# Causal latent attention with rotary embedding, quantised feed-forward, and cycled GELU layers

A Trainium2 kernel in raw Bass, and a series of changes to it. Each change is traced through the code, then its result is given.

The kernel handles 16 heads as 8 pairs; each head has 20 units of two key tiles, so a pair takes 40 slots in which PE issues scores, value products and side work. Scores rotate through the three banks of `ST`, side work (rotary products, row-max pieces, row transposes, sums, outputs) rotates through the three banks of `WK`, and `OU` and `RS` accumulate values and row sums. A prologue of 45 entries (16 rotary products, 26 max pieces, 3 row transposes) prepares the first head, with weight scaling, the feed-forward part and the first `LAG` units of scores placed between its entries. PE, DVE, the scalar engine, Pool and the SP queue each run their own program, and counting semaphores order them. After the heads come normalisation and three cycles of GELU layers.

## The inputs

The reference program's inputs, by name, type and shape:

~~~text
L0_attn_x: float32 [1, 2048, 128]
L0_attn_wq: float32 [1024, 128]
L0_attn_w_kv_down: float32 [64, 128]
L0_attn_w_k_up: float32 [1024, 64]
L0_attn_w_v_up: float32 [1024, 64]
L0_attn_wo: float32 [128, 1024]
L0_ffn_weight: float32 [128, 128]
L0_ffn_ln_gamma: float32 [128]
L0_ffn_ln_beta: float32 [128]
L1_attn_q_weight: float32 [128, 16, 8]
L1_attn_v_weight: float32 [128, 16, 8]
L1_attn_out_w: float32 [128, 128]
L1_attn_out_b: float32 [128]
L1_ffn_cn_w1: float32 [128, 128]
L1_ffn_cn_b1: float32 [128]
L1_ffn_cn_w2: float32 [128, 64]
L1_ffn_cn_b2: float32 [64]
L1_ffn_cn_w3: float32 [64, 32]
L1_ffn_cn_b3: float32 [32]
L1_ffn_cn_w4: float32 [32, 1]
L1_ffn_cn_b4: float32 [1]
L1_ffn_gc_w1: float32 [128, 64]
L1_ffn_gc_b1: float32 [64]
L1_ffn_gc_w2: float32 [64, 32]
L1_ffn_gc_b2: float32 [32]
L1_ffn_gc_w3: float32 [32, 1]
L1_ffn_gc_b3: float32 [1]
L1_ffn_adaptive_range: float32 [1]
~~~

## The kernel

This version passes the check below. Parts that the changes do not touch are left out, as marked.

~~~python
from contextlib import ExitStack
import concourse.bass as bass
from concourse import mybir
F32 = mybir.dt.float32
BF16 = mybir.dt.bfloat16
F16 = mybir.dt.float16
I32 = mybir.dt.int32
ALU = mybir.AluOpType
ACT = mybir.ActivationFunctionType
AX = mybir.AxisListType
P = 128
S = 2048
D = 128
H = 16
HD = 64
L = 64
PAIRS = H // 2
CH = 512
NCH = S // CH
NT = S // P
UNITS = sum((4 * c + 4) // 2 for c in range(NCH))
LAG = 3
WORK_BANKS = 3
POOL_UNITS = (26, 28, 32, 34, 36)
HIGH_LAG = 3
PBUF = 4
RA_BUFS = 4
MSHIFT = 2048.0
SUM_SCALE = 32.0
TWIST_SIGNS = (1.0, -1.0, -1.0, 1.0)
NEG = -1.0e30
LN_EPS, FFN_EPS, EPS, QB = 1e-5, 1e-3, 1e-5, 128.0
CYCLES = 3
UNIT = [(c, k) for c in range(NCH) for k in range(0, 4 * c + 4, 2)]
CHUNK_END = {u: c for u, (c, k) in enumerate(UNIT) if k == 4 * c + 2}
PIECES = [(t, k, min(CH, (t + 1) * P - k)) for t in range(NT) for k in range(0, (t + 1) * P, CH)]
MAXES = len(PIECES)
PER_SLOT = 2
AHEAD = 13
ROPES = 4 * NCH
ROPE_FIRST = 5
SUM_LAG, OUT_LAG = 3, 4
SLOTS = 2 * UNITS
START = 5
CHUNK_MAXED = {max(p for p, (t, _, _) in enumerate(PIECES) if t // 4 == c): c for c in range(NCH)}
def works_of_slot(w, more):
    def pieces(w):
        e, p = divmod((w + AHEAD) * PER_SLOT, MAXES)
        return [(e, p + j) for j in range(PER_SLOT)] if e < 2 or more else []
# ... lines 50 to 62 left out
def plan(slots, first, more):
    n, uses = first, {}
    for w in slots:
        uses[w] = []
        for place in works_of_slot(w, more):
            uses[w].append([(*use, n + j) for j, use in enumerate(place)])
            n += len(place)
    return uses
def in_order(uses):
    return [use for w in uses for place in uses[w] for use in place]
PROLOGUE = [("rope", r) for r in range(ROPES)]
for _p in range(AHEAD * PER_SLOT):
    PROLOGUE += [("max", _p)] + ([("mrow", CHUNK_MAXED[_p])] if _p in CHUNK_MAXED else [])
POOL_LOWS = [{g - UNITS * e for g in POOL_UNITS if g // UNITS == e} for e in range(2)]
def pool_units(g):
    return g // SLOTS * len(POOL_UNITS) + sum(p < g % SLOTS for p in POOL_UNITS)
BODY = plan(range(START, SLOTS + START), 0, True)
LAST = plan(range(START, SLOTS + START), 0, False)
BEFORE = len(PROLOGUE) + len(in_order(plan(range(START), 0, True)))
FIRST = (len(in_order(BODY)) - BEFORE) % WORK_BANKS
PEELED = plan(range(START), FIRST + len(PROLOGUE), True)
FFN_AFTER = (13, 15, 17, 19)
SCORES_AFTER = 21
PIECES_BEFORE = (START + AHEAD) * PER_SLOT
ROWS_BEFORE = sum(kind == "mrow" for kind, *_ in PROLOGUE + in_order(PEELED))
def build(nc, x, wqT, wqpT, wkT, wkpT, wv, woT, mats, cols, rows, cosT, sinT, out):
    with ExitStack() as ctx:
        def sb(name, shape, dt=F32):
            return ctx.enter_context(nc.sbuf_tensor(name, shape, dt))
        def ps(name, shape):
            return ctx.enter_context(nc.psum_tensor(name, shape, F32))
        def sem(name):
            return ctx.enter_context(nc.semaphore(name))
        ST = ps("ST", [P, 3, CH])
        WK = ps("WK", [P, WORK_BANKS, CH])
        OU = ps("OU", [P, CH])
        RS = ps("RS", [P, CH])
        X = sb("X", [P, NT, D])
        XN = sb("XN", [P, NT, D])
        ACC = sb("ACC", [P, NT, D])
        XNT = sb("XNT", [P, S])
        XH = sb("XH", [P, S], F16)
        XL = sb("XL", [P, S], F16)
        LT = sb("LT", [P, S], F16)
        LS = sb("LS", [P, NT, 2, L], F16)
        COS = sb("COS", [P, S])
        SIN = sb("SIN", [P, S])
        WQH = sb("WQH", [P, 2, H * HD], F16)
        WQL = sb("WQL", [P, 2, H * HD], F16)
        WKH = sb("WKH", [P, 2, H * HD], F16)
        WKL = sb("WKL", [P, 2, H * HD], F16)
        GGH = sb("GGH", [P, H * D], F16)
        GGL = sb("GGL", [P, H * D], BF16)
        MA = sb("MA", [P, mats.shape[1]])
        CO = sb("CO", [P, cols.shape[1]])
        RW = sb("RW", [1, rows.shape[1]])
        QS = sb("QS", [P, 2, S], F16)
        QM = sb("QM", [HD + 1, 2, S], F16)
        KK = sb("KK", [P, 2, S], F16)
        KL = sb("KL", [HD + 1, 2, S], F16)
        SG = sb("SG", [P, 4, S], F16)
        PR = sb("PR", [P, PBUF, 2, CH])
        PL = sb("PL", [P, PBUF, 2, CH], F16)
        SUMS = sb("SUMS", [P, 2, 2, CH])
        SUMH = sb("SUMH", [P, 2, 2, CH], F16)
        SUML = sb("SUML", [P, 2, 2, CH], BF16)
        RL = sb("RL", [P, 2, 4])
        MP = sb("MP", [P, NT, 4])
        NM = sb("NM", [P, NT])
        MM = sb("MM", [P, 2, 4], F16)
        MT = sb("MT", [4, 2, P], F16)
        ST6 = sb("ST6", [P, NT, 6])
        MV = sb("MV", [P, NT, 2])
        SD = sb("SD", [P, NT])
        RD = sb("RD", [P, NT])
        RD2 = sb("RD2", [P, NT])
        AM = sb("AM", [P, 6])
        AMG = sb("AMG", [P, 6])
        EX = sb("EX", [P, 6])
        IV = sb("IV", [P, 6])
        SC = sb("SC", [P, 8])
        TC = sb("TC", [P, 16])
        ONE = sb("ONE", [P, 32], BF16)
        IDB = sb("IDB", [P, P], BF16)
        IDH = sb("IDH", [P, P], F16)
        MK = sb("MK", [P, 2, P], BF16)
        SEL = sb("SEL", [P, 1])
        SELB = sb("SELB", [P, 1], BF16)
        EPSC = sb("EPSC", [P, 2])
        WT = sb("WT", [P, 2 * D])
        M1 = sb("M1", [P, 2, D])
        RAW = PR[:, :, :, :].rearrange("p b j n -> p (b j n)")
        WQ = RAW[:, 0:2 * H * HD].rearrange("p (a n) -> p a n", a=2)
        WKU = RAW[:, 2 * H * HD:4 * H * HD].rearrange("p (a n) -> p a n", a=2)
        WV = SUMS[0:HD, :, :, :].rearrange("p b s n -> p (b s n)").rearrange("p (h a l) -> p h a l", h=H, a=2)
        WO = PL[0:HD, :, :, :].bitcast(F32).rearrange("p b j n -> p (b j n)").rearrange("p (h m) -> p h m", h=H)
        Z = XN
        ZT = XNT
        RA = XN[:, :, :].rearrange("p (b t) d -> p b (t d)", b=RA_BUFS)
        RB = XNT[:, :].rearrange("p (b j n) -> p b j n", b=2, j=2)
        RB0 = ACC[:, :, :].rearrange("p (b j t) d -> p b j (t d)", b=2, j=2)
        TW = SG[:, 0:2, :].bitcast(F32).rearrange("p a n -> p (a n)")
        H1 = PR[:, :, 0, :]
        H2 = PR[:, 0:2, 1, :]
        S0 = XN[:, :, :].rearrange("p (c t) d -> p c (t d)", c=NCH)
        H3 = PR[:, 2, 1, :]
        TH = PL[:, :, :, :].bitcast(F32).rearrange("p b j n -> p b (j n)")
        B4 = (ST[:, 0, :], ST[:, 1, :], ST[:, 2, :], WK[:, 2, :])
        LATS_BANKS = (OU, RS)
        GG_BANKS = (ST[:, 0, :], ST[:, 1, :], ST[:, 2, :], OU[:, :])
        ZT_BANKS = (RS[:, :], ST[:, 0, :], ST[:, 1, :], ST[:, 2, :])
        FFN_BANKS = (OU[:, :], RS[:, :], OU[:, :], RS[:, :])
        NB = (WK[:, 0, :], WK[:, 1, :], OU[:, :], RS[:, :])
        PH = PR[:, :, :, :].bitcast(BF16).rearrange("p b j (n two) -> p b j n two", two=2)[:, :, :, :, 1]
        def mat(n, rows_=P, cols_=D):
            return MA[0:rows_, n * D:n * D + cols_]
        (IDENT, WD2, W_FFN, MASK_QK, MASK_KQ, Q1, Q1T, V1, WO1T, BLK,
         CW1, CW2, CW3, CW4, GW1, GW2, GW3) = range(17)
        (C_B1, C_B2, C_B3, C_B4, G_B1, G_B2, G_B3, AR, SIGN, GAMMA, BETA) = range(11)
        x_in, w_in, m_in = sem("x_in"), sem("w_in"), sem("m_in")
        t_in, g_in = sem("t_in"), sem("g_in")
        dve = sem("dve_chain")
        pool = sem("pool_chain")
        var_ready, std_ready = sem("var_ready"), sem("std_ready")
# ... lines 187 to 221 left out
        def bank_of(n):
            return n % WORK_BANKS
        def scores_bank(w, j):
            return (2 * (w % SLOTS) + j - 2 * START) % (2 * SLOTS) % 3
# ... lines 226 to 235 left out
        def _(sp):
# ... lines 237 to 239 left out
            sp.dma_start(RW[:, :], rows).then_inc(m_in, 16)
            sp.dma_start(WQ[:, 0, :], wqT).then_inc(w_in, 16)
            sp.dma_start(WQ[:, 1, :], wqpT).then_inc(w_in, 16)
            for half in range(2):
                sp.dma_start(WKU[half * L:half * L + L, 0, :], wkT).then_inc(w_in, 16)
                sp.dma_start(WKU[half * L:half * L + L, 1, :], wkpT).then_inc(w_in, 16)
            sp.dma_start(COS[:, :], cosT).then_inc(t_in, 16)
            sp.dma_start(SIN[:, :], sinT).then_inc(t_in, 16)
# ... lines 248 to 250 left out
            def stack_q(slot, i, pair_):
                n = pair_ * (2 * NCH)
                q0 = slot * HD
                sp.wait_ge(high_ready, i * (2 * NCH) + (n + NCH))
                sp.wait_ge(low_ready, i * (2 * NCH) + (n + NCH))
                if pair_:
                    sp.wait_ge(scores_ready, 2 * (i * SLOTS + (slot + 1) * UNITS))
                sp.dma_start(QS[0:HD, slot, :], SG[q0:q0 + HD, 0, :]).then_inc(stacked[slot], 16)
                sp.dma_start(QS[HD:P, slot, :], SG[q0:q0 + HD, 1, :]).then_inc(stacked[slot], 16)
            def stack_k(slot, i, pair_):
# ... lines 261 to 263 left out
                sp.dma_start(KK[HD:P, slot, :], SG[q0:q0 + HD, 2, :]).then_inc(stacked[slot], 16)
                sp.dma_start(QM[0:HD, slot, :], SG[q0:q0 + HD, 0, :]).then_inc(stacked_low[slot], 16)
                sp.wait_ge(low_ready, i * (2 * NCH) + (n + 2 * NCH))
                sp.dma_start(KL[0:HD, slot, :], SG[q0:q0 + HD, 3, :]).then_inc(stacked_low[slot], 16)
            def mrow(i, e, c):
                sp.wait_ge(mt_copied, i * (2 * NCH) + e * NCH + c + 1)
                sp.dma_start(QM[HD:HD + 1, e % 2, c * CH:(c + 1) * CH], MT[:, c % 2, :]).then_inc(mrow_stacked[c % 2], 16)
            for slot in range(2):
                stack_q(slot, 0, 0)
# ... lines 273 to 276 left out
            def pair(i, more):
                for e, c in ((0, 3), (1, 0), (1, 1)):
                    mrow(i, e, c)
                if more:
                    stack_q(0, i, 1)
                mrow(i, 1, 2)
                if more:
                    stack_k(0, i, 1)
                for e, c in ((1, 3),) + (((2, 0), (2, 1)) if more else ()):
                    mrow(i, e, c)
                if more:
                    stack_q(1, i, 1)
                    stack_k(1, i, 1)
                    mrow(i, 2, 2)
# ... lines 291 to 310 left out
        def _(pe):
# ... lines 312 to 317 left out
            for c in range(NCH):
                pe.wait_ge(xn_ready, 4 * c + 4)
                tile_T(lambda t: XN[:, t, :], c, None, xnt_ready)
            pe.matmul(RS[:, 0:D], mat(V1), mat(Q1), start=True, stop=True).then_inc(m1_ready, 1)
            pe.wait_ge(wd_ready, 1)
            for c in range(NCH):
                pe.wait_ge(xt_copied, c + 1)
                pe.matmul(B4[c], WT[:, 0:P], XNT[:, c * CH:(c + 1) * CH], start=True, stop=True).then_inc(latt_ready, 1)
            pe.wait_ge(m1_copied, 1)
            pe.matmul(RS[:, 0:D], M1[:, 0, :], mat(WO1T), start=True, stop=True).then_inc(m1_ready, 1)
            def latent_by_token():
                pe.wait_ge(m1_copied, 3)
# ... lines 330 to 345 left out
            def ffn_transposes():
                pe.wait_ge(z_scaled, 1)
                pe.wait_ge(lats_used, 2)
                pe.wait_ge(latt_used, NCH)
                for c in range(NCH):
                    for t in range(4):
                        mm = pe.transpose(ZT_BANKS[c][:, t * P:(t + 1) * P], Z[:, 4 * c + t, :], mat(IDENT))
                    mm.then_inc(zt_ready, 1)
            def ffn(c):
                pe.wait_ge(wf_ready, 1)
                pe.wait_ge(gg_used, 4)
                pe.wait_ge(z_ready, 1)
                if c >= 2:
                    pe.wait_ge(acc_ready, c - 1)
                for t in range(4):
                    mm = pe.matmul(FFN_BANKS[c][:, t * P:(t + 1) * P],
                                   ZT[:, (4 * c + t) * P:(4 * c + t + 1) * P], WT[:, P:2 * P],
                                   start=True, stop=True, skip_group_check=True)
                mm.then_inc(ffn_ready, 1)
            def rope(r, n, pair_):
                kind, c, swapped = r // (2 * NCH), r // 2 % NCH, r % 2
                bank = WK[:, bank_of(n), :]
                cs = slice(c * CH, (c + 1) * CH)
                def w(t):
                    return t[:, swapped, 0:P] if isinstance(pair_, int) and pair_ == 0 else t[:, swapped, bass.ds(pair_ * P, P)]
                if kind == 0:
# ... lines 372 to 378 left out
            def max_piece(p, n, slot):
                t, k, w = PIECES[p]
                bank = WK[:, bank_of(n), 0:w]
                diagonal = k + w == (t + 1) * P
                mm = pe.matmul(bank, QS[:, slot, t * P:(t + 1) * P], KK[:, slot, k:k + w],
                               start=True, stop=not diagonal)
                if diagonal:
                    mm = pe.matmul(WK[:, bank_of(n), w - P:w], IDB[:, :], MK[:, 0, :], start=False, stop=True)
                mm.then_inc(max_ready, 1)
            def mrow(c, n, chunks):
                pe.wait_ge(mparts_ready, chunks + 1)
                pe.transpose(WK[:, bank_of(n), :].bitcast(F16)[0:4, 0:P], MM[:, c % 2, :], IDH[:, :])\
                    .then_inc(mrow_ready, 1)
            def scores(g, j, units):
                slot, (c, k0) = g // UNITS % 2, UNIT[g % UNITS]
                k, n = k0 + j, scores_bank(g - LAG, j)
                n0 = max(0, k - 4 * c) * P
                q = slice(c * CH + n0, (c + 1) * CH)
                diagonal = k >= 4 * c
                at = (2 * (g - LAG - START) + j) % (2 * SLOTS)
                back = 3 if at >= 3 else at - max(b for b in range(-3, 0) if (b + 2 * SLOTS) % 3 == n)
                if not isinstance(units, int) or 2 * g + j >= back:
                    pe.wait_ge(probs_ready, 2 * (units + g) + j + 1 - back)
                pe.matmul(ST[:, n, n0:CH], KK[:, slot, k * P:(k + 1) * P], QS[:, slot, q], start=True, stop=False)
                mm = pe.matmul(ST[:, n, n0:CH], KL[:, slot, k * P:(k + 1) * P], QM[:, slot, q],
                               start=False, stop=not diagonal)
                if diagonal:
                    mm = pe.matmul(ST[:, n, n0:n0 + P], IDB[:, :], MK[:, 1, :], start=False, stop=True)
                mm.then_inc(scores_ready, 1)
            def values(g, chunks):
# ... lines 409 to 422 left out
                for j in range(2):
                    row = 0 if c == 0 else 64 * j
                    for part, src in enumerate((PH, PL)):
                        mm = pe.matmul(RS[row + 32 * part:row + 32 * part + 32, n0[j]:CH], ONE[:, :],
                                       src[:, b, j, n0[j]:CH], start=(k0 == 0 and (j == 0 or c > 0)),
                                       stop=(k0 == 4 * c + 2), skip_group_check=True)
                mm.then_inc(unit_summed, 1)
            def sums(e, c, n):
                rows_ = HD if c == 0 else P
# ... lines 432 to 444 left out
            def pair(i, slots, more, before=None):
                units = i * SLOTS
                used = list(before or [])
                def work(kind, a, e, n):
                    if len(used) < WORK_BANKS:
                        was = in_order(BODY)[len(used) - WORK_BANKS:][0]
                        assert was[0] == "max" or was[:2] == ("sum", 0)
                        if was[0] == "sum":
                            pe.wait_ge(rl_ready, i * (2 * NCH) + 1)
                        pe.wait_ge(piece_done, i * (2 * MAXES) + PIECES_BEFORE)
                        pe.wait_ge(mt_copied, i * (2 * NCH) + ROWS_BEFORE)
                    else:
                        was, b, f = used[-WORK_BANKS][:3]
                        pe.wait_ge(*((rope_product, b + 1) if f is None else bank_read(was, b, f, i)))
                    used.append((kind, a, e))
                    if kind == "rope":
                        rope(a, n, i + 1)
                    elif kind == "mrow":
                        mrow(a, n, i * (2 * NCH) + e * NCH + a)
                    elif kind == "max":
                        if a == 0:
                            pe.wait_ge(stacked[e % 2], i * 64 + 64 * (e // 2 + 1))
                        max_piece(a, n, e % 2)
                    elif kind == "sum":
                        pe.wait_ge(sums_low, i * (2 * NCH) + e * NCH + a + 1)
                        sums(e, a, n)
                    else:
                        outs(e, a, n, i)
                for w, (first, second, last) in slots.items():
                    g = w + LAG
                    made = g < SLOTS or more
                    for use in first:
                        work(*use)
                    if made:
                        c, k0 = UNIT[g % UNITS]
                        if k0 == 0:
                            if c == 0:
                                pe.wait_ge(stacked_low[g // UNITS % 2], i * 32 + 32 * (g // SLOTS) + 32)
                            pe.wait_ge(mrow_stacked[c % 2], i * 64 + 32 * (g // UNITS) + 16 * (c // 2) + 16)
                        scores(g, 0, units)
                    for use in second:
                        work(*use)
                    if made:
                        scores(g, 1, units)
                    if w < SLOTS or more:
                        (e, u) = divmod(w, UNITS)
                        c, k0 = UNIT[u]
                        if u in POOL_LOWS[e % 2]:
                            pe.wait_ge(low_probs_pool, i * len(POOL_UNITS) + pool_units(w) + 1)
                        else:
                            pe.wait_ge(low_probs, i * (SLOTS - len(POOL_UNITS)) + w - pool_units(w) + 1)
                        values(w, i * (2 * NCH) + e * NCH + c)
                    for use in last:
                        work(*use)
            pe.wait_ge(const_ready, 1)
            for n, (kind, a) in enumerate(PROLOGUE):
                if n >= WORK_BANKS:
                    was, b = PROLOGUE[n - WORK_BANKS]
                    pe.wait_ge({"rope": rope_product, "max": piece_done, "mrow": mt_copied}[was], b + 1)
                if kind == "rope":
                    if n == 0:
# ... lines 506 to 510 left out
                    if a == NCH:
                        pe.wait_ge(m1_copied, 2)
                        pe.matmul(RS[:, 0:D], mat(Q1T), M1[:, 1, :], start=True, stop=True).then_inc(m1_ready, 1)
                    if a == 2 * NCH - 1:
                        latent_by_token()
                    if a == ROPES - 1:
                        ffn_transposes()
                        latent_to_model()
                elif kind == "max":
                    if a == 0:
                        pe.wait_ge(stacked[0], 64)
                    max_piece(a, n + FIRST, 0)
                    if a in FFN_AFTER:
                        ffn(FFN_AFTER.index(a))
                    if a == SCORES_AFTER:
                        pe.sem_inc(unit_summed, PBUF)
                        pe.wait_ge(stacked_low[0], 32)
                        pe.wait_ge(kl_ready, 1)
                    if SCORES_AFTER <= a < SCORES_AFTER + LAG:
                        g = a - SCORES_AFTER
                        c, k0 = UNIT[g]
                        if k0 == 0:
                            pe.wait_ge(mrow_stacked[c % 2], 16)
                        scores(g, 0, 0)
                        scores(g, 1, 0)
                else:
                    mrow(a, n + FIRST, a)
            pe.wait_ge(acc_ready, NCH)
            pair(0, PEELED, True, before=[(kind, a, 0) for kind, a in PROLOGUE])
            with pe.Fori(0, PAIRS - 1) as i:
                pair(i, BODY, True)
            pair(PAIRS - 1, LAST, False)
            pe.wait_ge(ou_copied, H * NCH)
            pe.wait_ge(rs_copied, H * NCH)
            pe.wait_ge(probs_ready, 2 * H * UNITS)
            pe.wait_ge(acc_ready, H * NCH + NCH)
            def layer_1(n):
                cs = slice(n % NCH * CH, (n % NCH + 1) * CH)
                if n < NCH:
                    pe.wait_ge(x1t_copied, n + 1)
                else:
# ... lines 552 to 584 left out
            def transposed(c):
                pe.wait_ge(x1n, 4 * c + 4)
                tile_T(lambda t: XN[:, t, :], c, None, x1t)
# ... lines 588 to 631 left out
        def _(v):
# ... lines 633 to 662 left out
            v.tensor_reduce(AM[:, 0:1], WQ[:, 0, :], AX.X, ALU.max, apply_absolute_value=True)
            v.tensor_reduce(AM[:, 2:3], WKU[:, 0, :], AX.X, ALU.max, apply_absolute_value=True).then_inc(am_ready, 1)
            v.wait_ge(std_ready, 2)
            v.reciprocal(RD2[:, :], SD[:, :]).then_inc(rd2_ready, 1)
# ... lines 667 to 679 left out
            v.wait_ge(m1_ready, 1)
            v.tensor_tensor(M1[:, 0, :], RS[:, 0:D], mat(BLK), ALU.mult).then_inc(m1_copied, 1)
            for c in range(NCH):
                cs = slice(c * CH, (c + 1) * CH)
# ... lines 684 to 693 left out
            v.wait_ge(m1_ready, 2)
            v.tensor_copy(M1[:, 1, :], RS[:, 0:D]).then_inc(m1_copied, 1)
            link(v.tensor_scalar(SC[:, 1:2], EX[:, 0:1], EX[:, 1:2], HD ** -0.5, ALU.mult, ALU.mult))
            v.tensor_scalar(SC[:, 0:1], SC[:, 1:2], EX[:, 2:3], None, ALU.mult)
            def z_part_1():
                v.wait_ge(zt_copied, NCH)
                v.tensor_reduce(AM[:, 0:1], ZT[:, :], AX.X, ALU.max, apply_absolute_value=True)\
                    .then_inc(zmax_ready, 1)
            def z_part_2():
                v.wait_ge(zmaxg_ready, 1)
                link(v.reciprocal(SC[:, 2:3], AMG[:, 0:1]))
                link(v.tensor_scalar(SC[:, 2:3], SC[:, 2:3], QB, None, ALU.mult))
                link(v.tensor_scalar(ZT[:, :], ZT[:, :], SC[:, 2:3], QB - EPS, ALU.mult, ALU.min))
                v.tensor_scalar(ZT[:, :], ZT[:, :], EPS - QB, None, ALU.max).then_inc(z_ready, 1)
            def other_weights():
                v.wait_ge(g_in, 48)
                v.tensor_reduce(AM[0:HD, 3:4], WV[:, :, 0, :], AX.XY, ALU.max, apply_absolute_value=True)
                v.tensor_reduce(AM[0:HD, 4:5], WO[:, :, :], AX.XY, ALU.max, apply_absolute_value=True)
                v.tensor_reduce(AM[:, 5:6], mat(W_FFN), AX.X, ALU.add, apply_absolute_value=True).then_inc(am_ready, 1)
            def scales():
                v.wait_ge(amg_ready, 3)
                link(powers_of_two(3, 5))
                v.tensor_scalar(SC[:, 6:7], IV[:, 3:4], IV[:, 4:5], None, ALU.mult).then_inc(gg_scale, 1)
                v.wait_ge(gg_scale, 1)
                link(v.tensor_scalar(SC[:, 7:8], IV[:, 1:2], 1.0 / SUM_SCALE, None, ALU.mult))
                v.tensor_scalar(SELB[:, :], SEL[:, :], SC[:, 6:7], SC[:, 7:8], ALU.mult, ALU.mult)
                link(v.tensor_scalar(SC[:, 3:4], AMG[:, 5:6], 1.0 / (D * D), None, ALU.mult))
                link(v.tensor_scalar(SC[:, 4:5], SC[:, 3:4], EPS, None, ALU.add))
                link(v.reciprocal(SC[:, 4:5], SC[:, 4:5]))
                link(v.tensor_scalar(WT[:, P:2 * P], mat(W_FFN), SC[:, 4:5], 1.0, ALU.mult, ALU.min))
                link(v.tensor_scalar(WT[:, P:2 * P], WT[:, P:2 * P], -1.0, 12582912.0, ALU.max, ALU.add))
                v.tensor_scalar(WT[:, P:2 * P], WT[:, P:2 * P], -12582912.0, None, ALU.add).then_inc(wf_ready, 1)
                link(v.tensor_scalar(SC[:, 5:6], AMG[:, 0:1], SC[:, 3:4], 1.0 / QB, ALU.mult, ALU.mult))
            def gg_lows():
                for q in range(4):
                    at = slice(q * CH, (q + 1) * CH)
                    v.wait_ge(gg_high, q + 1)
                    v.scalar_tensor_tensor(out=GGL[:, at], in0=GG_BANKS[q], scalar=SC[:, 6:7], in1=GGH[:, at],
                                           op0=ALU.mult, op1=ALU.subtract).then_inc(gg_used, 1)
            def add_ffn(c):
                if c == 0:
                    v.wait_ge(low_ready, 2 * NCH)
                v.wait_ge(ffn_ready, c + 1)
                v.scalar_tensor_tensor(out=ACC[:, 4 * c:4 * c + 4, :].rearrange("p t d -> p (t d)"),
                                       in0=FFN_BANKS[c], scalar=SC[:, 5:6],
                                       in1=X[:, 4 * c:4 * c + 4, :].rearrange("p t d -> p (t d)"),
                                       op0=ALU.mult, op1=ALU.add).then_inc(acc_ready, 1)
            v.wait_ge(t_in, 32)
            between = {2: z_part_2, 5: scales, 9: gg_lows}
            def max_of(p, n, h):
                t, k, w = PIECES[p]
                v.wait_ge(max_ready, h * MAXES + p + 1)
                v.tensor_reduce(MP[:, t, k // CH:k // CH + 1], WK[:, bank_of(n), 0:w], AX.X, ALU.max)\
                    .then_inc(piece_done, 1)
            def mneg(c, i, e):
                chunks = i * (2 * NCH) + e * NCH + c
                v.wait_ge(piece_done, (i * (2 * MAXES) + e * MAXES) + max(p for p, d in CHUNK_MAXED.items() if d == c) + 1)
                best = MP[:, 4 * c:4 * c + 4, 0]
                if c:
                    v.tensor_reduce(NM[:, 4 * c:4 * c + 4], MP[:, 4 * c:4 * c + 4, 0:c + 1], AX.X, ALU.max)\
                        .then_inc(mneg_ready, 1)
                    best = NM[:, 4 * c:4 * c + 4]
                    v.wait_ge(mneg_ready, i * (2 * NCH - 2) + e * (NCH - 1) + c)
                if not (isinstance(i, int) and i == 0 and e == 0 and c < 2):
                    v.wait_ge(mrow_ready, chunks - 1)
                v.tensor_scalar(MM[:, c % 2, :], best, -1.0 / MSHIFT, None, ALU.mult).then_inc(mparts_ready, 1)
            def mrow_copy(c, n, chunks):
                v.wait_ge(mrow_ready, chunks + 1)
                v.tensor_copy(MT[:, c % 2, :], WK[:, bank_of(n), :].bitcast(F16)[0:4, 0:P]).then_inc(mt_copied, 1)
            def low_of(g, units):
                c, k0 = UNIT[g % UNITS]
                b = g % PBUF
                v.wait_ge(probs_ready, 2 * (units + g + 1))
                if k0 < 4 * c:
                    last = v.tensor_tensor(PL[:, b, :, :], PR[:, b, :, :], PH[:, b, :, :], ALU.subtract)
                else:
                    for j in range(2):
                        n0 = (k0 + j - 4 * c) * P
                        last = v.tensor_tensor(PL[:, b, j, n0:CH], PR[:, b, j, n0:CH], PH[:, b, j, n0:CH],
                                               ALU.subtract)
                last.then_inc(low_probs, 1)
# ... lines 775 to 777 left out
            def add_out(c, n, chunks):
                v.wait_ge(out_ready, chunks + 1)
                v.wait_ge(rl_ready, chunks + 1)
                v.wait_ge(acc_ready, chunks + NCH)
                for t in range(4):
                    a = ACC[:, 4 * c + t, :]
                    last = v.scalar_tensor_tensor(out=a, in0=WK[:, bank_of(n), t * P:(t + 1) * P],
                                                  scalar=RL[:, c % 2, t:t + 1], in1=a,
                                                  op0=ALU.mult, op1=ALU.add)
                last.then_inc(acc_ready, 1)
            def works(uses, i):
                for kind, a, e, n in uses:
# ... lines 790 to 798 left out
                    elif kind == "mrow":
                        v.wait_ge(mrow_stacked[a % 2], i * 64 + 32 * e + 16 * (a // 2))
                        mrow_copy(a, n, chunks)
                    elif kind == "sum":
# ... lines 803 to 805 left out
            def stats(c):
                v.wait_ge(acc_ready, (H - 1) * NCH + c + 1 + NCH)
                for t in range(4 * c, 4 * c + 4):
                    last = v.bn_stats(ST6[:, t, :], ACC[:, t, :])
# ... lines 810 to 813 left out
            def pair(i, slots, more):
                for w, (first, second, last) in slots.items():
                    works(first, i)
                    works(second, i)
                    if (w + 1 < SLOTS or more) and (w + 1) % SLOTS not in POOL_UNITS:
                        low_of(w + 1, i * SLOTS)
                    works(last, i)
                    for kind, c, e, _ in first:
                        if kind == "out" and e == 1 and not more and c < NCH - 1:
                            stats(c)
            for n, (kind, a) in enumerate(PROLOGUE, FIRST):
                if kind == "rope":
                    k, c, swapped = a // 2, a // 2 % NCH, a % 2
                    v.wait_ge(rope_ready, a + 1)
                    if k >= 2 and swapped == 0:
                        v.wait_ge(low_ready, k - 1)
                    v.tensor_tensor(RB0[:, k % 2, swapped, :], WK[:, bank_of(n), :],
                                    (COS, SIN)[swapped][:, c * CH:(c + 1) * CH], ALU.mult)\
# ... lines 832 to 836 left out
                    if a == NCH + 1:
                        v.wait_ge(m1_ready, 3)
                        v.tensor_copy(M1[:, 0, :], RS[:, 0:D]).then_inc(m1_copied, 1)
                    if a == ROPES - 1:
                        other_weights()
                        z_part_1()
                    if a == 3 * NCH - 1:
                        for g in range(2):
                            v.wait_ge(lats_high, g + 1)
                            v.tensor_tensor(LS[:, 8 * g:8 * g + 8, 1, :],
                                            LATS_BANKS[g][:, :].rearrange("p (t l) -> p t l", l=L),
                                            LS[:, 8 * g:8 * g + 8, 0, :], ALU.subtract).then_inc(lats_used, 1)
                elif kind == "max":
                    max_of(a, n, 0)
                    if a in CHUNK_MAXED:
                        mneg(CHUNK_MAXED[a], 0, 0)
                    if a in between:
                        between[a]()
                    if a - 2 in FFN_AFTER:
                        add_ffn(FFN_AFTER.index(a - 2))
                else:
                    if a == 2:
                        v.wait_ge(mrow_stacked[0], 16)
                    mrow_copy(a, n, a)
            low_of(0, 0)
            pair(0, PEELED, True)
            with v.Fori(0, PAIRS - 1) as i:
                pair(i, BODY, True)
            pair(PAIRS - 1, LAST, False)
            stats(NCH - 1)
            v.wait_ge(x1_std, 1)
            link(v.reciprocal(RD[:, :], SD[:, :]))
            for t in range(NT):
                v.tensor_scalar(XN[:, t, :], ACC[:, t, :], MV[:, t, 0:1], RD[:, t:t + 1],
                                ALU.subtract, ALU.mult).then_inc(x1n, 1)
            link(v.tensor_scalar(TC[:, 10:11], CO[:, C_B4:C_B4 + 1], 0.5, None, ALU.mult))
            link(v.tensor_scalar(TC[:, 11:12], CO[:, G_B3:G_B3 + 1], 0.5, None, ALU.mult))
# ... lines 874 to 884 left out
            for cyc in range(CYCLES):
# ... lines 886 to 895 left out
                for c in range(NCH):
# ... lines 897 to 899 left out
                    if cyc < CYCLES - 1:
                        link(prod)
                        v.tensor_tensor(COS[:, cs], S0[:, c, :], TH[:, c, :], ALU.add).then_inc(cn_out, 1)
                    else:
                        prod.then_inc(cn_out, 1)
            for c in range(NCH):
                v.wait_ge(y_ready, c + 1)
                v.tensor_tensor(X[:, 4 * c:4 * c + 4, :].rearrange("p t d -> p (t d)"),
                                ACC[:, 4 * c:4 * c + 4, :].rearrange("p t d -> p (t d)"),
                                B4[c], ALU.add).then_inc(y_done, 1)
        @block.scalar
        def _(act):
# ... lines 912 to 920 left out
            for k, (raw, hi) in enumerate(((WQ, WQH), (WKU, WKH))):
                act.activation(hi[:, :, 0:P], raw[:, :, 0:P], ACT.Copy, scale=IV[:, 2 * k:2 * k + 1]).then_inc(w0_high, 1)
            for c in range(NCH):
                act.wait_ge(latt_ready, c + 1)
# ... lines 925 to 929 left out
            def probs(g, units):
                c, k0 = UNIT[g % UNITS]
                act.wait_ge(unit_summed, units + g + 1)
                for j in range(2):
                    n0 = max(0, k0 + j - 4 * c) * P
                    act.wait_ge(scores_ready, 2 * (units + g) + j + 1)
                    act.activation(PR[:, g % PBUF, j, n0:CH], ST[:, scores_bank(g - LAG, j), n0:CH], ACT.Exp,
                                   scale=SC[:, 0:1]).then_inc(probs_ready, 1)
            def copy_chunk(e, c, w, i):
                act.wait_ge(unit_summed, i * SLOTS + PBUF + w + 1)
                if not isinstance(i, int) or i > 0 or c >= 2:
                    act.wait_ge(acc_ready, i * (2 * NCH) + e * NCH + c - 1 + NCH)
                n = i * (2 * NCH) + e * NCH + c + 1
                act.activation(SUMS[:, c % 2, 0, :], OU[:, :], ACT.Copy, scale=1.0 / SUM_SCALE).then_inc(ou_copied, 1)
                act.activation(SUMS[:, c % 2, 1, :], RS[:, :], ACT.Copy).then_inc(rs_copied, 1)
                act.wait_ge(ou_copied, n)
                act.wait_ge(rs_copied, n)
# ... lines 947 to 951 left out
            def pair(i, slots, more):
                for w, (first, second, last) in slots.items():
                    k, odd = divmod(w - ROPE_FIRST - HIGH_LAG, 2)
                    if more and not odd and 0 <= k < 2 * NCH:
                        if k == 0:
                            for slot in range(2):
                                act.wait_ge(stacked[slot], i * 64 + 64)
                                act.wait_ge(stacked_low[slot], i * 32 + 32)
                        high(k, i * (2 * NCH) + 2 * NCH + k)
                    for kind, a, e, n in second:
                        if kind == "rope":
                            rope_copy(a, n, i)
                    if w + LAG < SLOTS or more:
                        probs(w + LAG, i * SLOTS)
                    e, u = divmod(w, UNITS)
                    if u in CHUNK_END and (w < SLOTS or more):
                        copy_chunk(e, CHUNK_END[u], w, i)
# ... lines 969 to 981 left out
            for k, (raw, hi) in enumerate(((WQ, WQH), (WKU, WKH))):
                act.wait_ge(w_scaled, k + 1)
                for j in range(2):
                    act.activation(hi[:, j, P:H * HD], raw[:, j, P:H * HD], ACT.Copy).then_inc(w_high, 1)
            act.wait_ge(gg_scale, 1)
            for q in range(4):
                act.wait_ge(gg_ready, q + 1)
                act.activation(GGH[:, q * CH:(q + 1) * CH], GG_BANKS[q], ACT.Copy, scale=SC[:, 6:7]).then_inc(gg_high, 1)
            act.wait_ge(w_low, 4)
            for g in range(LAG):
# ... lines 992 to 1003 left out
            def gelu(dst, bank, bias, ready):
                act.activation(dst, bank, ACT.Gelu, bias=CO[:, bias:bias + 1]).then_inc(ready, 1)
# ... lines 1006 to 1032 left out
        def _(pool):
            pool.memset(KL[HD:HD + 1, :, :], MSHIFT).then_inc(kl_ready, 1)
            pool.wait_ge(kl_ready, 1)
            pool.wait_ge(am_ready, 1)
            pool.partition_all_reduce(AMG[:, 0:3], AM[:, 0:3], P, bass.bass_isa.ReduceOp.max).then_inc(amg_ready, 1)
            pool.wait_ge(amg_ready, 1)
            pool.wait_ge(rd2_ready, 1)
# ... lines 1040 to 1043 left out
            def rotated(k):
                kind, c = divmod(k, NCH)
                return 2 * kind, slice(c * CH, (c + 1) * CH)
            def add(k, n):
                pool.wait_ge(rope_product, n * 2 + 2)
                pool.tensor_tensor(RB[:, k % 2, 0, :], RB[:, k % 2, 0, :], RB[:, k % 2, 1, :], ALU.add).then_inc(rope_summed, 1)
            def low(k, n, rb=RB):
                part, cs = rotated(k)
                pool.wait_ge(high_ready, n + 1)
                pool.tensor_tensor(SG[:, part + 1, cs], rb[:, k % 2, 0, :], SG[:, part, cs], ALU.subtract)\
                    .then_inc(low_ready, 1)
            for k in range(2 * NCH):
                low(k, k, RB0)
            def scale_weights(k):
                raw = (WQ, WKU)[k]
                pool.tensor_scalar(raw[:, :, P:H * HD], raw[:, :, P:H * HD], IV[:, 2 * k:2 * k + 1], None, ALU.mult)\
                    .then_inc(w_scaled, 1)
            pool.wait_ge(low_ready, 2 * NCH)
            pool.wait_ge(am_ready, 2)
            pool.partition_all_reduce(AMG[:, 3:5], AM[:, 3:5], P, bass.bass_isa.ReduceOp.max).then_inc(amg_ready, 1)
            pool.partition_all_reduce(AMG[:, 5:6], AM[:, 5:6], P, bass.bass_isa.ReduceOp.add).then_inc(amg_ready, 1)
            pool.wait_ge(amg_ready, 3)
            scale_weights(0)
            pool.wait_ge(w_scaled, 1)
            pool.wait_ge(zmax_ready, 1)
            pool.partition_all_reduce(AMG[:, 0:1], AM[:, 0:1], P, bass.bass_isa.ReduceOp.max)\
                .then_inc(zmaxg_ready, 1)
            pool.wait_ge(zmaxg_ready, 1)
            scale_weights(1)
            for k, (raw, hi, lo) in enumerate(((WQ, WQH, WQL), (WKU, WKH, WKL))):
                for j in range(2):
                    pool.wait_ge(w_high, 2 * k + j + 1)
                    pool.tensor_tensor(lo[:, j, P:H * HD], raw[:, j, P:H * HD], hi[:, j, P:H * HD], ALU.subtract)\
                        .then_inc(w_low, 1)
            def low_of(g, units):
                c, k0 = UNIT[g % UNITS]
                assert k0 < 4 * c
                pool.wait_ge(probs_ready, 2 * (units + g + 1))
                pool.tensor_tensor(PL[:, g % PBUF, :, :], PR[:, g % PBUF, :, :], PH[:, g % PBUF, :, :], ALU.subtract)\
                    .then_inc(low_probs_pool, 1)
            def pair(i, slots, more):
                for w, (first, second, last) in slots.items():
                    if (w + 2 < SLOTS or more) and (w + 2) % SLOTS in POOL_UNITS:
                        low_of(w + 2, i * SLOTS)
                    e, u = divmod(w - 1, UNITS)
                    if u in CHUNK_END and w > 0 and (w - 1 < SLOTS or more):
                        c = CHUNK_END[u]
                        pool.wait_ge(sums_high, i * (2 * NCH) + e * NCH + c + 1)
                        pool.tensor_tensor(SUML[:, c % 2, :, :], SUMS[:, c % 2, :, :], SUMH[:, c % 2, :, :],
                                           ALU.subtract).then_inc(sums_low, 1)
                    for kind, r, e, n in second:
                        if kind == "rope":
                            k, j = divmod(r, 2)
                            part, cs = rotated(k)
                            m = i * (2 * NCH) + 2 * NCH + k
                            pool.wait_ge(low_ready, m - 1)
                            pool.wait_ge(rope_copied, i * ROPES + r + 1)
                            pool.tensor_tensor(RB[:, k % 2, j, :], RA[:, r % RA_BUFS, :], (COS, SIN)[j][:, cs],
                                               ALU.mult).then_inc(rope_product, 1)
                            if j == 1:
                                add(k, m)
                                if k:
                                    low(k - 1, m - 1)
                            if r == ROPES - 1:
                                low(k, m)
# ... lines 1109 to 1122 left out
def kernel(**inputs):
# ... lines 1124 to 1128 left out
    def swapped(w):
        return w.reshape(H, 2, HD // 2, -1)[:, ::-1].reshape(H * HD, -1)
# ... lines 1131 to 1144 left out
    vecs = [g[c + "b1"], np.tile(g[c + "b2"], 2), np.tile(g[c + "b3"], 4), np.broadcast_to(g[c + "b4"], (P,)),
# ... lines 1146 to 1160 left out
    args = {k: nc.dram_tensor(k, a.shape, mb.dt.from_np(a.dtype), kind="ExternalInput").ap()
            for k, a in arrays.items()}
    args["out"] = nc.dram_tensor("out", (S, D), F32, kind="ExternalOutput").ap()
# ... lines 1164 to 1167 left out
~~~

## The check

Each version is built for the chip and then run in the instruction-level simulator with its race detector on. The run must end, and the outputs must be finite and agree with the reference within bounds. A version can fail by a data race (a PSUM bank conflict among them), a semaphore race, a deadlock, NaN or inf, wrong values, a read of memory that it has not written, or a refusal by the build. The simulator fills memory that was never written with NaN and refuses most reads of bytes that still belong to an earlier tile.

## Change 1, to the kernel above

~~~diff
--- before.py
+++ after.py
@@ -520,22 +520,20 @@
                     if a == 0:
                         pe.wait_ge(stacked[0], 64)
                     max_piece(a, n + FIRST, 0)
-                    if a in FFN_AFTER:
-                        ffn(FFN_AFTER.index(a))
-                    if a == SCORES_AFTER:
-                        pe.sem_inc(unit_summed, PBUF)
-                        pe.wait_ge(stacked_low[0], 32)
-                        pe.wait_ge(kl_ready, 1)
-                    if SCORES_AFTER <= a < SCORES_AFTER + LAG:
-                        g = a - SCORES_AFTER
-                        c, k0 = UNIT[g]
-                        if k0 == 0:
-                            pe.wait_ge(mrow_stacked[c % 2], 16)
-                        scores(g, 0, 0)
-                        scores(g, 1, 0)
+                    if a in (17, 19, 21, 23):
+                        ffn((a - 17) // 2)
                 else:
                     mrow(a, n + FIRST, a)
             pe.wait_ge(acc_ready, NCH)
+            pe.sem_inc(unit_summed, PBUF)
+            pe.wait_ge(stacked_low[0], 32)
+            pe.wait_ge(kl_ready, 1)
+            for g in range(LAG):
+                c, k0 = UNIT[g]
+                if k0 == 0:
+                    pe.wait_ge(mrow_stacked[c % 2], 16)
+                scores(g, 0, 0)
+                scores(g, 1, 0)
             pair(0, PEELED, True, before=[(kind, a, 0) for kind, a in PROLOGUE])
             with pe.Fori(0, PAIRS - 1) as i:
                 pair(i, BODY, True)
~~~

The change issues `ffn` after pieces 17, 19, 21 and 23 and the first `LAG` units of `scores` after the prologue's `acc_ready` wait. Two things are to be checked: whether PE can issue each `ffn` without a `piece_done` that comes after the `add_ffn` waiting for it, and whether `probs` can free the `ST` banks for these `scores` before DVE reaches `low_of(0, 0)`.

DVE runs `add_ffn(0)` to `add_ffn(3)` after pieces 15, 17, 19 and 21, when `piece_done` is 16, 18, 20 and 22. PE issues a prologue entry once the entry three earlier is done. Pieces 12 to 23 are consecutive entries, so piece 17 needs `piece_done` 15, 19 needs 17, 21 needs 19 and 23 needs 21. Each is one below what DVE has posted when it stops. `ffn(2)` and `ffn(3)` also need `acc_ready` 1 and 2, which `add_ffn(0)` and `add_ffn(1)` post. `scales` and `gg_lows` ran after pieces 5 and 9. Every `ffn` can be issued, and `acc_ready` reaches 4.

`scores` for units 0 to 2 uses banks 1, 2, 0, 1, 2, 0 with `back` equal to 3. The first three wait for no `probs_ready`; the next three wait for 1, 2 and 3. `probs` waits for `unit_summed`, raised by 4 before the loop, and `scores_ready`, which PE posts; DVE posts neither. `low_of(0, 0)` waits for `probs_ready` 2, served by the first two `scores`. Nothing here waits in a circle.

Verdict: it passes the check.

Result: the version passed the check.

## Change 2, on top of change 1

~~~diff
--- before.py
+++ after.py
@@ -81,8 +81,6 @@
 BEFORE = len(PROLOGUE) + len(in_order(plan(range(START), 0, True)))
 FIRST = (len(in_order(BODY)) - BEFORE) % WORK_BANKS
 PEELED = plan(range(START), FIRST + len(PROLOGUE), True)
-FFN_AFTER = (13, 15, 17, 19)
-SCORES_AFTER = 21
 PIECES_BEFORE = (START + AHEAD) * PER_SLOT
 ROWS_BEFORE = sum(kind == "mrow" for kind, *_ in PROLOGUE + in_order(PEELED))
 def build(nc, x, wqT, wqpT, wkT, wkpT, wv, woT, mats, cols, rows, cosT, sinT, out):
@@ -171,7 +169,7 @@
         LATS_BANKS = (OU, RS)
         GG_BANKS = (ST[:, 0, :], ST[:, 1, :], ST[:, 2, :], OU[:, :])
         ZT_BANKS = (RS[:, :], ST[:, 0, :], ST[:, 1, :], ST[:, 2, :])
-        FFN_BANKS = (OU[:, :], RS[:, :], OU[:, :], RS[:, :])
+        FFN_BANKS = (OU[:, :], RS[:, :], ST[:, 0, :], ST[:, 1, :])
         NB = (WK[:, 0, :], WK[:, 1, :], OU[:, :], RS[:, :])
         PH = PR[:, :, :, :].bitcast(BF16).rearrange("p b j (n two) -> p b j n two", two=2)[:, :, :, :, 1]
         def mat(n, rows_=P, cols_=D):
@@ -355,8 +353,6 @@
                 pe.wait_ge(wf_ready, 1)
                 pe.wait_ge(gg_used, 4)
                 pe.wait_ge(z_ready, 1)
-                if c >= 2:
-                    pe.wait_ge(acc_ready, c - 1)
                 for t in range(4):
                     mm = pe.matmul(FFN_BANKS[c][:, t * P:(t + 1) * P],
                                    ZT[:, (4 * c + t) * P:(4 * c + t + 1) * P], WT[:, P:2 * P],
@@ -728,14 +724,14 @@
                     v.wait_ge(gg_high, q + 1)
                     v.scalar_tensor_tensor(out=GGL[:, at], in0=GG_BANKS[q], scalar=SC[:, 6:7], in1=GGH[:, at],
                                            op0=ALU.mult, op1=ALU.subtract).then_inc(gg_used, 1)
-            def add_ffn(c):
-                if c == 0:
-                    v.wait_ge(low_ready, 2 * NCH)
-                v.wait_ge(ffn_ready, c + 1)
-                v.scalar_tensor_tensor(out=ACC[:, 4 * c:4 * c + 4, :].rearrange("p t d -> p (t d)"),
-                                       in0=FFN_BANKS[c], scalar=SC[:, 5:6],
-                                       in1=X[:, 4 * c:4 * c + 4, :].rearrange("p t d -> p (t d)"),
-                                       op0=ALU.mult, op1=ALU.add).then_inc(acc_ready, 1)
+            def add_ffn():
+                v.wait_ge(low_ready, 2 * NCH)
+                for c in range(NCH):
+                    v.wait_ge(ffn_ready, c + 1)
+                    v.scalar_tensor_tensor(out=ACC[:, 4 * c:4 * c + 4, :].rearrange("p t d -> p (t d)"),
+                                           in0=FFN_BANKS[c], scalar=SC[:, 5:6],
+                                           in1=X[:, 4 * c:4 * c + 4, :].rearrange("p t d -> p (t d)"),
+                                           op0=ALU.mult, op1=ALU.add).then_inc(acc_ready, 1)
             v.wait_ge(t_in, 32)
             between = {2: z_part_2, 5: scales, 9: gg_lows}
             def max_of(p, n, h):
@@ -850,12 +846,11 @@
                         mneg(CHUNK_MAXED[a], 0, 0)
                     if a in between:
                         between[a]()
-                    if a - 2 in FFN_AFTER:
-                        add_ffn(FFN_AFTER.index(a - 2))
                 else:
                     if a == 2:
                         v.wait_ge(mrow_stacked[0], 16)
                     mrow_copy(a, n, a)
+            add_ffn()
             low_of(0, 0)
             pair(0, PEELED, True)
             with v.Fori(0, PAIRS - 1) as i:
@@ -1052,22 +1047,19 @@
                     .then_inc(low_ready, 1)
             for k in range(2 * NCH):
                 low(k, k, RB0)
-            def scale_weights(k):
-                raw = (WQ, WKU)[k]
+            for k, raw in enumerate((WQ, WKU)):
                 pool.tensor_scalar(raw[:, :, P:H * HD], raw[:, :, P:H * HD], IV[:, 2 * k:2 * k + 1], None, ALU.mult)\
                     .then_inc(w_scaled, 1)
             pool.wait_ge(low_ready, 2 * NCH)
+            pool.wait_ge(w_scaled, 2)
+            pool.wait_ge(zmax_ready, 1)
+            pool.partition_all_reduce(AMG[:, 0:1], AM[:, 0:1], P, bass.bass_isa.ReduceOp.max)\
+                .then_inc(zmaxg_ready, 1)
+            pool.wait_ge(zmaxg_ready, 1)
             pool.wait_ge(am_ready, 2)
             pool.partition_all_reduce(AMG[:, 3:5], AM[:, 3:5], P, bass.bass_isa.ReduceOp.max).then_inc(amg_ready, 1)
             pool.partition_all_reduce(AMG[:, 5:6], AM[:, 5:6], P, bass.bass_isa.ReduceOp.add).then_inc(amg_ready, 1)
             pool.wait_ge(amg_ready, 3)
-            scale_weights(0)
-            pool.wait_ge(w_scaled, 1)
-            pool.wait_ge(zmax_ready, 1)
-            pool.partition_all_reduce(AMG[:, 0:1], AM[:, 0:1], P, bass.bass_isa.ReduceOp.max)\
-                .then_inc(zmaxg_ready, 1)
-            pool.wait_ge(zmaxg_ready, 1)
-            scale_weights(1)
             for k, (raw, hi, lo) in enumerate(((WQ, WQH, WQL), (WKU, WKH, WKL))):
                 for j in range(2):
                     pool.wait_ge(w_high, 2 * k + j + 1)
~~~

The change gives the last two `ffn` chunks `ST` banks without an `acc_ready` wait, runs `add_ffn` after DVE's prologue, and has Pool scale weights earlier. Two things are to be checked: whether `ST[:, 0, :]` and `ST[:, 1, :]` belong to `ffn` alone from `gg_used` until `add_ffn` reads them, and whether `IV` is final and `WQ` and `WKU` have no unscaled reader left when Pool scales them.

`GG_BANKS` holds `ST[:, 0, :]` and `ST[:, 1, :]`; `gg_lows` is their last reader, after `gg_high`, and posts `gg_used`. Every `ffn` waits for `gg_used` 4, so chunks 2 and 3 write drained banks. The prologue's pieces use `WK`. `scores`, the next writer of `ST`, follows `pe.wait_ge(acc_ready, NCH)`, and the four increments are `add_ffn`'s reads of `FFN_BANKS`. DVE's prologue no longer waits for `ffn`, and PE waits for `acc_ready` only after piece 25, so both reach the end. `low_ready` 8 still keeps `add_ffn` off `ACC` while `RB0` is read there.

Pool scales after `low(7, 7, RB0)`. The rotated queries and keys that the `low` calls read come from weights which the `w0_high` loop scaled by `IV[:, 0:1]` and `IV[:, 2:3]`, so both columns are written by then; `powers_of_two(3, 5)` serves columns 3 and 4. Those copies read columns `0:P`, while Pool writes from `P`. The whole-width reductions into `AM` precede `am_ready` 1, which Pool awaited earlier. The copies into `hi` from `P` on wait for `w_scaled`. Scaling now precedes Pool's wait for 2, so that wait is met.

Verdict: it passes the check.

Result: the version passed the check.

## Change 3, on top of change 2

~~~diff
--- before.py
+++ after.py
@@ -353,6 +353,8 @@
                 pe.wait_ge(wf_ready, 1)
                 pe.wait_ge(gg_used, 4)
                 pe.wait_ge(z_ready, 1)
+                if c >= 2:
+                    pe.wait_ge(acc_ready, c - 1)
                 for t in range(4):
                     mm = pe.matmul(FFN_BANKS[c][:, t * P:(t + 1) * P],
                                    ZT[:, (4 * c + t) * P:(4 * c + t + 1) * P], WT[:, P:2 * P],
~~~

The change makes `ffn` wait, for chunks 2 and 3, until `acc_ready` reaches `c - 1` before its matmuls. Two things are to be checked: whether DVE can raise `acc_ready` to `c - 1` in `add_ffn` without any prologue piece that PE issues after that wait, and whether `FFN_BANKS[2]` and `FFN_BANKS[3]` are free of earlier readers when those matmuls write them.

In the version it starts from, `add_ffn()` is one call after DVE's whole prologue loop, so its first `acc_ready` increment comes after DVE has handled pieces 0 to 25. PE issues `ffn(2)` after piece 21, through `ffn((a - 17) // 2)`, and chunk 2 now waits for `acc_ready` 1 there. PE has posted `max_ready` 22 times, for pieces 0 to 21. DVE reduces those and stops in `max_of` for piece 22, which needs `max_ready` 23. That increment belongs to the next `max_piece` in PE's program, behind the `acc_ready` wait. PE waits for `add_ffn`, `add_ffn` waits for DVE's piece 22, and piece 22 waits for PE. The circle is closed with `acc_ready` at 0.

`FFN_BANKS[2]` and `FFN_BANKS[3]` are `ST[:, 0, :]` and `ST[:, 1, :]`. DVE's `gg_lows`, run after piece 9, reads them as `GG_BANKS`, and `pe.wait_ge(gg_used, 4)` in the same `ffn` covers that. The banks are free; the first place decides. The scalar engine's `probs` parks too, since `pe.sem_inc(unit_summed, PBUF)` follows the prologue.

Verdict: it deadlocks.

Result: the version deadlocked.

~~~text
DeadlockException: Deadlock detected!
simulate(): machine quiescent with 31 timeline(s) still parked — deadlock:
  core 0 I-3763: parked on SemWait { wait: SyncWait { sync_type: semaphore, id: 144, ant_name: Some("max_ready"), wait_mode: sem_ge_imm, wait_value: Some(23), wait_reg: None }, receive_overhead_ns: 7 }
  core 0 I-3765: parked on DeviceAcquire { device: Engine { engine: DVE, component: WAIT_STAGE }, role: OTHER, parts: DeviceParts { mask: 65535, mode: 0 } }
  core 0 I-3767: parked on DeviceAcquire { device: Engine { engine: DVE, component: WAIT_STAGE }, role: OTHER, parts: DeviceParts { mask: 65535, mode: 0 } }
  core 0 I-3769: parked on DeviceAcquire { device: Engine { engine: DVE, component: WAIT_STAGE }, role: OTHER, parts: DeviceParts { mask: 65535, mode: 0 } }
[cut]
~~~
